# Pool engine's per-unit order of pixel pre-adds and weight normalisation in the attention pipeline

A Trainium2 kernel in raw Bass, reviewed for correctness before it was run.

## The reference

~~~python
import numpy as np
import jax
import jax.numpy as jnp
def _softmax(x, axis=-1):
    return jax.nn.softmax(x, axis=axis)
def _gelu(x):
    return jax.nn.gelu(x, approximate=True)
def _silu(x):
    return jax.nn.silu(x)
def _sigmoid(x):
    return jax.nn.sigmoid(x)
def _layernorm(x, axis=-1, eps=1e-05):
    m = jnp.mean(x, axis=axis, keepdims=True)
    v = jnp.var(x, axis=axis, keepdims=True)
    return (x - m) / jnp.sqrt(v + eps)
def _scatter_add(tgt, idx, src, axis=0):
    return tgt.at[idx].add(src)
def _segment_sum(src, seg, n):
    return jax.ops.segment_sum(src, seg, n)
kernel_name = 'mk_vit_tower_postln_d1_tok_img256_r4_67c5bc'
def setup_inputs(seed: int=0):
    np.random.seed(seed)
    _w = jnp.asarray
    def _rec_inputs():
        import jax
        import jax.numpy as jnp
        _rk = jax.random.key(seed)
        x = -0.000125008 + 0.999885 * jax.random.normal(jax.random.fold_in(_rk, 1), (64, 64, 64, 64), jnp.float32)
        return x
    x = _rec_inputs()
    def _L0_tok_setup():
        import jax, jax.numpy as jnp
        import numpy as np
        B, C, H, W = (32, 64, 64, 64)
        STRIDE, HEADS = (4, 8)
        def _ln(x, w, b):
            mu = x.mean(-1, keepdims=True)
            var = ((x - mu) ** 2).mean(-1, keepdims=True)
            return (x - mu) * jax.lax.rsqrt(var + 1e-05) * w + b
        key = jax.random.key(seed)
        ks = jax.random.split(key, 4)
        return {'features': jax.random.normal(ks[0], (B, C, H, W), dtype=jnp.float32), 'ln_q_w': jnp.ones((C,), jnp.float32), 'ln_q_b': jnp.zeros((C,), jnp.float32), 'Wq': jax.random.normal(ks[1], (C, C), dtype=jnp.float32) * 0.02, 'ln_kv_w': jnp.ones((C,), jnp.float32), 'ln_kv_b': jnp.zeros((C,), jnp.float32), 'Wkv': jax.random.normal(ks[2], (2 * C, C), dtype=jnp.float32) * 0.02, 'proj_w': jax.random.normal(ks[3], (C, C), dtype=jnp.float32) * 0.02, 'proj_b': jnp.zeros((C,), jnp.float32), 'conv_stride': STRIDE, 'num_heads': HEADS}
    _L0_tok_all = _L0_tok_setup()
    _L0_tok_in = {k: v for k, v in _L0_tok_all.items() if k in ('ln_q_w', 'ln_q_b', 'Wq', 'ln_kv_w', 'ln_kv_b', 'Wkv', 'proj_w', 'proj_b')}
    del _L0_tok_all
    def _L0_attn_setup():
        import jax, jax.numpy as jnp
        import numpy as np
        from jax import lax
        def _solve_im(u, a, W_B, b_B, dt):
            s = 1.0 / (1.0 + dt * dt * a)
            Bu = jnp.einsum('bnq,pq->bnp', u, W_B) + b_B
            f_x = dt * s * Bu
            f_z = dt * dt * s * Bu
            dsa = dt * s * a
            ds = dt * s
            def step(carry, f):
                x, z = carry
                fx, fz = f
                x_new = s * x - dsa * z + fx
                z_new = ds * x + s * z + fz
                return ((x_new, z_new), z_new)
            Bsz, _, q = u.shape
            init = (jnp.zeros((Bsz, q), u.dtype), jnp.zeros((Bsz, q), u.dtype))
            _, z_t = lax.scan(step, init, (jnp.moveaxis(f_x, 1, 0), jnp.moveaxis(f_z, 1, 0)))
            return jnp.moveaxis(z_t, 0, 1)
        def _reference_tuple_inner(u, a, W_B, b_B, W_C, b_C, W_D, b_D):
            N = u.shape[1]
            dt = 1.0 / N
            y = _solve_im(u, a, W_B, b_B, dt)
            x = jnp.einsum('bnq,pq->bnp', y, W_C) + b_C + (jnp.einsum('bnq,pq->bnp', u, W_D) + b_D)
            x = jax.nn.gelu(x, approximate=False)
            out = x * jax.nn.sigmoid(x) + u
            return (out, y)
        key = jax.random.key(seed)
        ks = jax.random.split(key, 8)
        B, N, q = (16, 1024, 64)
        sc = float(1.0 / np.sqrt(q))
        return {'u': jax.random.normal(ks[0], (B, N, q), jnp.float32), 'a': jax.random.normal(ks[1], (q,), jnp.float32), 'W_B': jax.random.normal(ks[2], (q, q), jnp.float32) * sc, 'b_B': jax.random.normal(ks[3], (q,), jnp.float32) * sc, 'W_C': jax.random.normal(ks[4], (q, q), jnp.float32) * sc, 'b_C': jax.random.normal(ks[5], (q,), jnp.float32) * sc, 'W_D': jax.random.normal(ks[6], (q, q), jnp.float32) * sc, 'b_D': jax.random.normal(ks[7], (q,), jnp.float32) * sc}
    _L0_attn_all = _L0_attn_setup()
    _L0_attn_in = {k: v for k, v in _L0_attn_all.items() if k in ('a', 'W_B', 'b_B', 'W_C', 'b_C', 'W_D', 'b_D')}
    del _L0_attn_all
    def _L0_ffn_setup():
        import jax, jax.numpy as jnp
        import numpy as np
        B, A = (1024, 8)
        IN, OUT = (64, 64)
        SH1, SH2 = (64, 128)
        EH1, EH2 = (128, 64)
        E, TOPK = (4, 2)
        def _shared_mlp(x, W1, b1, W2, b2, W3, b3):
            h = jax.nn.relu(x @ W1 + b1)
            h = jax.nn.relu(h @ W2 + b2)
            return h @ W3 + b3
        def _experts_mlp(x, eW1, eb1, eW2, eb2, eW3, eb3):
            h = jax.nn.relu(jnp.einsum('baf,efh->ebah', x, eW1) + eb1[:, None, None, :])
            h = jax.nn.relu(jnp.einsum('ebah,ehg->ebag', h, eW2) + eb2[:, None, None, :])
            o = jnp.einsum('ebag,ego->ebao', h, eW3) + eb3[:, None, None, :]
            return jnp.moveaxis(o, 0, -1)
        key = jax.random.key(seed)
        ks = jax.random.split(key, 16)
        s = 0.05
        return {'x': jax.random.normal(ks[0], (B, A, IN), jnp.float32), 'sW1': jax.random.normal(ks[1], (IN, SH1), jnp.float32) * s, 'sb1': jnp.zeros((SH1,), jnp.float32), 'sW2': jax.random.normal(ks[2], (SH1, SH2), jnp.float32) * s, 'sb2': jnp.zeros((SH2,), jnp.float32), 'sW3': jax.random.normal(ks[3], (SH2, OUT), jnp.float32) * s, 'sb3': jnp.zeros((OUT,), jnp.float32), 'eW1': jax.random.normal(ks[4], (E, IN, EH1), jnp.float32) * s, 'eb1': jnp.zeros((E, EH1), jnp.float32), 'eW2': jax.random.normal(ks[5], (E, EH1, EH2), jnp.float32) * s, 'eb2': jnp.zeros((E, EH2), jnp.float32), 'eW3': jax.random.normal(ks[6], (E, EH2, OUT), jnp.float32) * s, 'eb3': jnp.zeros((E, OUT), jnp.float32), 'gW': jax.random.normal(ks[7], (IN, E), jnp.float32) * s, 'gb': jnp.zeros((E,), jnp.float32)}
    _L0_ffn_all = _L0_ffn_setup()
    _L0_ffn_in = {k: v for k, v in _L0_ffn_all.items() if k in ('sW1', 'sb1', 'sW2', 'sb2', 'sW3', 'sb3', 'eW1', 'eb1', 'eW2', 'eb2', 'eW3', 'eb3', 'gW', 'gb')}
    del _L0_ffn_all
    return {'x': x, 'L0_tok_ln_q_w': _L0_tok_in['ln_q_w'], 'L0_tok_ln_q_b': _L0_tok_in['ln_q_b'], 'L0_tok_Wq': _L0_tok_in['Wq'], 'L0_tok_ln_kv_w': _L0_tok_in['ln_kv_w'], 'L0_tok_ln_kv_b': _L0_tok_in['ln_kv_b'], 'L0_tok_Wkv': _L0_tok_in['Wkv'], 'L0_tok_proj_w': _L0_tok_in['proj_w'], 'L0_tok_proj_b': _L0_tok_in['proj_b'], 'L0_attn_a': _L0_attn_in['a'], 'L0_attn_W_B': _L0_attn_in['W_B'], 'L0_attn_b_B': _L0_attn_in['b_B'], 'L0_attn_W_C': _L0_attn_in['W_C'], 'L0_attn_b_C': _L0_attn_in['b_C'], 'L0_attn_W_D': _L0_attn_in['W_D'], 'L0_attn_b_D': _L0_attn_in['b_D'], 'L0_ffn_sW1': _L0_ffn_in['sW1'], 'L0_ffn_sb1': _L0_ffn_in['sb1'], 'L0_ffn_sW2': _L0_ffn_in['sW2'], 'L0_ffn_sb2': _L0_ffn_in['sb2'], 'L0_ffn_sW3': _L0_ffn_in['sW3'], 'L0_ffn_sb3': _L0_ffn_in['sb3'], 'L0_ffn_eW1': _L0_ffn_in['eW1'], 'L0_ffn_eb1': _L0_ffn_in['eb1'], 'L0_ffn_eW2': _L0_ffn_in['eW2'], 'L0_ffn_eb2': _L0_ffn_in['eb2'], 'L0_ffn_eW3': _L0_ffn_in['eW3'], 'L0_ffn_eb3': _L0_ffn_in['eb3'], 'L0_ffn_gW': _L0_ffn_in['gW'], 'L0_ffn_gb': _L0_ffn_in['gb']}
def reference(x, L0_tok_ln_q_w, L0_tok_ln_q_b, L0_tok_Wq, L0_tok_ln_kv_w, L0_tok_ln_kv_b, L0_tok_Wkv, L0_tok_proj_w, L0_tok_proj_b, L0_attn_a, L0_attn_W_B, L0_attn_b_B, L0_attn_W_C, L0_attn_b_C, L0_attn_W_D, L0_attn_b_D, L0_ffn_sW1, L0_ffn_sb1, L0_ffn_sW2, L0_ffn_sb2, L0_ffn_sW3, L0_ffn_sb3, L0_ffn_eW1, L0_ffn_eb1, L0_ffn_eW2, L0_ffn_eb2, L0_ffn_eW3, L0_ffn_eb3, L0_ffn_gW, L0_ffn_gb):
    import jax
    import jax.numpy as jnp
    def _L0_tok_ref(features, ln_q_w, ln_q_b, Wq, ln_kv_w, ln_kv_b, Wkv, proj_w, proj_b, conv_stride, num_heads):
        import jax, jax.numpy as jnp
        import numpy as np
        B, C, H, W = (32, 64, 64, 64)
        STRIDE, HEADS = (4, 8)
        def _ln(x, w, b):
            mu = x.mean(-1, keepdims=True)
            var = ((x - mu) ** 2).mean(-1, keepdims=True)
            return (x - mu) * jax.lax.rsqrt(var + 1e-05) * w + b
        s = conv_stride
        b, c, hh, ww = features.shape
        h, w = (hh // s, ww // s)
        hw, n, d = (h * w, s * s, c // num_heads)
        scale = c ** (-0.5)
        x = features.reshape(b, c, h, s, w, s)
        reduce_feats = x.mean((3, 5)).reshape(b, c, hw).transpose(0, 2, 1)
        unf = x.transpose(0, 1, 2, 4, 3, 5).reshape(b, c, hw, n).transpose(0, 2, 3, 1)
        q = _ln(reduce_feats, ln_q_w, ln_q_b) @ Wq.T
        q = q.reshape(b, hw, num_heads, d).transpose(0, 2, 1, 3)
        kv = _ln(unf, ln_kv_w, ln_kv_b) @ Wkv.T
        kv = kv.reshape(b, hw, n, 2, num_heads, d).transpose(3, 0, 4, 1, 2, 5)
        k, v = (kv[0], kv[1])
        attn = jax.nn.softmax(jnp.einsum('bhpd,bhpnd->bhpn', q * scale, k), axis=-1)
        aggre = jnp.einsum('bhpn,bhpnd->bhpd', attn, v)
        aggre = aggre.transpose(0, 2, 1, 3).reshape(b, hw, c)
        return reduce_feats + aggre @ proj_w.T + proj_b
    def _L0_attn_ref(u, a, W_B, b_B, W_C, b_C, W_D, b_D):
        import jax, jax.numpy as jnp
        import numpy as np
        from jax import lax
        def _solve_im(u, a, W_B, b_B, dt):
            s = 1.0 / (1.0 + dt * dt * a)
            Bu = jnp.einsum('bnq,pq->bnp', u, W_B) + b_B
            f_x = dt * s * Bu
            f_z = dt * dt * s * Bu
            dsa = dt * s * a
            ds = dt * s
            def step(carry, f):
                x, z = carry
                fx, fz = f
                x_new = s * x - dsa * z + fx
                z_new = ds * x + s * z + fz
                return ((x_new, z_new), z_new)
            Bsz, _, q = u.shape
            init = (jnp.zeros((Bsz, q), u.dtype), jnp.zeros((Bsz, q), u.dtype))
            _, z_t = lax.scan(step, init, (jnp.moveaxis(f_x, 1, 0), jnp.moveaxis(f_z, 1, 0)))
            return jnp.moveaxis(z_t, 0, 1)
        def _reference_tuple_inner(u, a, W_B, b_B, W_C, b_C, W_D, b_D):
            N = u.shape[1]
            dt = 1.0 / N
            y = _solve_im(u, a, W_B, b_B, dt)
            x = jnp.einsum('bnq,pq->bnp', y, W_C) + b_C + (jnp.einsum('bnq,pq->bnp', u, W_D) + b_D)
            x = jax.nn.gelu(x, approximate=False)
            out = x * jax.nn.sigmoid(x) + u
            return (out, y)
        return _reference_tuple_inner(u, a, W_B, b_B, W_C, b_C, W_D, b_D)[0]
    def _L0_ffn_ref(x, sW1, sb1, sW2, sb2, sW3, sb3, eW1, eb1, eW2, eb2, eW3, eb3, gW, gb):
        import jax, jax.numpy as jnp
        import numpy as np
        B, A = (1024, 8)
        IN, OUT = (64, 64)
        SH1, SH2 = (64, 128)
        EH1, EH2 = (128, 64)
        E, TOPK = (4, 2)
        def _shared_mlp(x, W1, b1, W2, b2, W3, b3):
            h = jax.nn.relu(x @ W1 + b1)
            h = jax.nn.relu(h @ W2 + b2)
            return h @ W3 + b3
        def _experts_mlp(x, eW1, eb1, eW2, eb2, eW3, eb3):
            h = jax.nn.relu(jnp.einsum('baf,efh->ebah', x, eW1) + eb1[:, None, None, :])
            h = jax.nn.relu(jnp.einsum('ebah,ehg->ebag', h, eW2) + eb2[:, None, None, :])
            o = jnp.einsum('ebag,ego->ebao', h, eW3) + eb3[:, None, None, :]
            return jnp.moveaxis(o, 0, -1)
        all_out = _experts_mlp(x, eW1, eb1, eW2, eb2, eW3, eb3)
        shared = _shared_mlp(x, sW1, sb1, sW2, sb2, sW3, sb3)
        gates = jax.nn.softmax(x @ gW + gb, axis=-1)
        topv, topi = jax.lax.top_k(gates, TOPK)
        topw = jax.nn.softmax(topv, axis=-1)
        sel = jnp.take_along_axis(all_out, topi[:, :, None, :], axis=-1)
        gated = jnp.sum(sel * topw[:, :, None, :], axis=-1)
        return shared + gated
    h = _L0_tok_ref(x, L0_tok_ln_q_w, L0_tok_ln_q_b, L0_tok_Wq, L0_tok_ln_kv_w, L0_tok_ln_kv_b, L0_tok_Wkv, L0_tok_proj_w, L0_tok_proj_b, 4, 8)
    h = _layernorm(h + _L0_attn_ref(h, L0_attn_a, L0_attn_W_B, L0_attn_b_B, L0_attn_W_C, L0_attn_b_C, L0_attn_W_D, L0_attn_b_D), axis=-1)
    h = _layernorm(h + _L0_ffn_ref(h, L0_ffn_sW1, L0_ffn_sb1, L0_ffn_sW2, L0_ffn_sb2, L0_ffn_sW3, L0_ffn_sb3, L0_ffn_eW1, L0_ffn_eb1, L0_ffn_eW2, L0_ffn_eb2, L0_ffn_eW3, L0_ffn_eb3, L0_ffn_gW, L0_ffn_gb), axis=-1)
    return h
_drawn_inputs = setup_inputs
def setup_inputs(seed=0):
    import zlib
    import numpy as np
    out = dict(_drawn_inputs(seed))
    spreads = {'L0_tok_ln_q_w': (1.0, 0.6),
     'L0_tok_ln_q_b': (0.0, 2.0),
     'L0_tok_ln_kv_w': (1.0, 0.6),
     'L0_tok_ln_kv_b': (0.0, 0.661),
     'L0_tok_proj_b': (0.0, 0.1),
     'L0_ffn_sb1': (0.0, 0.722),
     'L0_ffn_sb2': (0.0, 0.1),
     'L0_ffn_sb3': (0.0, 0.1),
     'L0_ffn_eb1': (0.0, 0.8),
     'L0_ffn_eb2': (0.0, 0.545),
     'L0_ffn_eb3': (0.0, 0.1),
     'L0_ffn_gb': (0.0, 0.306)}
    factors = {'L0_tok_Wq': 45.527, 'L0_attn_a': 8.0, 'L0_attn_W_B': 3.605, 'L0_ffn_eW1': 2.771}
    for name, (base, spread) in spreads.items():
        noise = np.random.default_rng([zlib.crc32(name.encode()), seed]).standard_normal(out[name].shape)
        drawn = base * np.exp(spread * noise) if base else spread * noise
        out[name] = jnp.asarray(drawn.astype(out[name].dtype))
    for name, factor in factors.items():
        out[name] = (out[name] * factor).astype(out[name].dtype)
    return out
~~~

## The kernel before

This version passed the check below.

Parts that the change does not touch are left out, as marked.

~~~python
from contextlib import ExitStack
import numpy as np
import concourse.bass as bass
from concourse import mybir
ALU = mybir.AluOpType
ACT = mybir.ActivationFunctionType
AX = mybir.AxisListType
F32 = mybir.dt.float32
F32R = mybir.dt.float32r
P = 128
B, C, H, W = 64, 64, 64, 64
S = 4
N_PIX = S * S
HEADS = 8
D = C // HEADS
HW = (H // S) * (W // S)
PAIRS = B // 2
UNITS = PAIRS
PX = H * W
PT = HW // 2
CH = 512
NC = PX // 2 // CH
G32 = HW // 8
E = 4
NF = 4
DT = 1.0 / HW
L = 16
NCK = HW // L
EPS = 1e-5
ITERS = PAIRS // 2
G = 2 * HW // P
K_ONES, K_CEN, K_EYE, K_IND, K_AVG, K_UP, K_EPS, K_SEL, K_END = 0, 128, 256, 384, 448, 512, 528, 529, 1041
V_LNQW, V_LNQB, V_LNKW, V_LNKB, V_PROJB, V_A, V_BB, V_BC, V_BD, N_VEC = range(10)
T_RAW, T_PROJ, T_VEC, T_END = 0, 384, 512, 512 + N_VEC
# ... lines 35 to 37 left out
LOW = 32
N_ROUTE = LOW + 2 * E
SV_A, SV_S, SV_NM, SV_F, SV_FB, SV_CD, SV_NS, SV_G, N_SV = range(9)
N_COEFS = 17 + 4 * 4
HP = PAIRS * HW // 2
HS = HP // L
N_PIECE = HP // CH
Q = HS // 2
N_BLOCK, STEPS = 4, L // 4
STORE = 16
VALUE_ORDER = (0, 2, 1, 3)
N_PRE = 4
N_SUM = N_PIX - N_PRE
N_RES = 4
# ... lines 52 to 73 left out
def build(nc, t):
    ctx = ExitStack()
    with ctx:
        def sb(name, *shape):
            return ctx.enter_context(nc.sbuf_tensor("sb_" + name, list(shape), F32))
        def sem(name):
            return ctx.enter_context(nc.semaphore(name))
        ring = [ctx.enter_context(nc.psum_tensor(f"ring{i}", [P, 2, CH], F32)) for i in range(2)]
        qp = ctx.enter_context(nc.psum_tensor("qp", [P, 2, CH], F32))
        bank_sq = ctx.enter_context(nc.psum_tensor("bank_sq", [P, CH], F32))
        bank_ms = ctx.enter_context(nc.psum_tensor("bank_ms", [P, CH], F32))
# ... lines 85 to 114 left out
        with (nc.sbuf_tensor("sb_prodv", [P, 2, N_PIX, PT], F32) as prodv,
              nc.sbuf_tensor("sb_rows", [P, 2 * NC, N_PIX // 2, G32], F32) as rows):
            pass
        exact = ctx.enter_context(nc.sbuf_tensor("sb_exact", [P, H_END], F32R))
        b3_low = ctx.enter_context(nc.sbuf_tensor("sb_b3_low", [P, P], F32R))
        route = ctx.enter_context(nc.sbuf_tensor("sb_route", [P, CH], F32R))
        parts_q = ctx.enter_context(nc.sbuf_tensor("sb_parts_q", [P, 2, CH], F32R))
# ... lines 122 to 299 left out
        out_v = arena[:, HP + L * C:HP + 2 * L * C].rearrange("p (j n) -> p j n", j=L)
        vel = xsq[:, 0:CH]
        zalt = xsq[:, CH:CH + HS]
        valt = xsq[:, CH + HS:CH + 2 * HS]
        jump_tmp = (xsq[:, 5 * CH:5 * CH + HS], xsq[:, 5 * CH + HS:5 * CH + 2 * HS])
        zin = xsq[:, 2 * CH:3 * CH]
        vin = xsq[:, 3 * CH:4 * CH]
        def at(j):
            return slice(j * HS, (j + 1) * HS)
        def piece(n, size=CH):
            return slice(n * size, (n + 1) * size)
        def tokens_at(h, n, steps):
            return hT[:, :].rearrange("p (j n) -> p j n", j=L)[:, n * steps:(n + 1) * steps, h * HS:(h + 1) * HS]
        def block_of(a, b, s):
            return a.rearrange("p (j n) -> p j n", j=L)[:, STEPS * b:STEPS * (b + 1), s * Q:(s + 1) * Q]
        def by_step(bank):
            return bank.rearrange("p (j n) -> p j n", j=STEPS)
        def tokens_in(i):
            return tokens_at(i // N_PIECE, i % N_PIECE, 2)
        def tokens_of(g):
            return slice((g % 2) * HS + (g // 2) * P, (g % 2) * HS + (g // 2 + 1) * P)
        bank_cen, bank_var, bank_base = banks[3], banks[4], banks[5]
        bank_sum = banks[7]
        mix_banks = banks[0:3] + banks[6:7] + [bank_sum, bank_var]
        RING, SIDE = 4, 2
        order, place, uses, turn = {}, {}, [0] * (RING + 2), [0]
        def book(*use, side=None):
            if side is None:
                bank = turn[0] % RING
                turn[0] += 1
            else:
                bank = RING + side
            order[use] = len(order)
            place[use] = bank, uses[bank]
            uses[bank] += 1
        for i in range(ITERS + 1):
            if i < ITERS:
                book("shared1", i)
                for e in range(E):
                    for m in range(2):
                        book("expert1", i, e, m, side=m if e == SIDE else None)
                for m in range(2):
                    book("shared2", i, m)
            if i >= 1:
                for n in range(4):
                    book("spread", i - 1, n)
            if i < ITERS:
                for n in range(4):
                    book("expert2", i, n)
        def bank_of(*use):
            return mix_banks[place[use][0]]
        def wait_made(eng, *use):
            eng.wait_ge(ring_mm, order[use] + 1)
        def wait_taken(eng, *use):
            bank, earlier = place[use]
            eng.wait_ge(taken[bank], earlier + 1)
        def relu(eng, dst, bias, *use):
            wait_made(eng, *use)
            bank, done = bank_of(*use), taken[place[use][0]]
            if eng is nc.vector:
                eng.tensor_scalar(dst, bank[:, :], bias, 0.0, ALU.add, ALU.max).then_inc(done, 1)
            else:
                eng.activation(dst, bank[:, :], ACT.Relu, bias=bias).then_inc(done, 1)
        def relu_shared1(eng, i):
            if i >= 1:
                wait_made(eng, "shared2", i - 1, 1)
            relu(eng, h1s, ebias[:, 6:7], "shared1", i)
        def relu_expert1(eng, i, e, m):
            if i >= 1:
                wait_made(eng, "expert2", i - 1, 2 * (e // 2) + m)
            relu(eng, h1e[:, m, e], ebias[:, e:e + 1], "expert1", i, e, m)
        def relu_shared2(eng, i, m):
            if i >= 2:
                eng.wait_ge(sum_mm, i - 1)
            relu(eng, h2s[:, i % 2, m], ebias[:, 7:8], "shared2", i, m)
        def relu_expert2(eng, i, n):
            if i >= 1:
                wait_taken(eng, "spread", i - 1, n)
            relu(eng, h2e[:, n % 2, n // 2], ebias[:, 4 + n // 2:5 + n // 2], "expert2", i, n)
        def x_count(u, m):
            return (u - m) * 8 + (16 if m == 0 else 32)
        def first_patch_sums(eng, b):
            half = slice(b * NC, (b + 1) * NC)
            pix = x[:, 0].rearrange("p b c (n i) -> p (b c) n i", i=G32)[:, half]
            own = rows[:, half]
            done = [first_sums] * 4 if b == 0 else [sum8_ready, sum4_ready, sum2_ready, patch_summed]
            eng.wait_ge(*((x_first_half, 16) if b == 0 else (x_in[0], 16)))
            eng.tensor_tensor(own[:, :, :], pix[:, :, 0:8], pix[:, :, 8:16], ALU.add).then_inc(done[0], 1)
            eng.wait_ge(done[0], 1)
            eng.tensor_tensor(own[:, :, 0:4], own[:, :, 0:4], own[:, :, 4:8], ALU.add).then_inc(done[1], 1)
            eng.wait_ge(done[1], 2 if b == 0 else 1)
            eng.tensor_tensor(own[:, :, 0:2], own[:, :, 0:2], own[:, :, 2:4], ALU.add).then_inc(done[2], 1)
            eng.wait_ge(done[2], 3 if b == 0 else 1)
            eng.tensor_tensor(sum16[:, b * PT:(b + 1) * PT].rearrange("p (a i) -> p a i", i=G32), own[:, :, 0], own[:, :, 1],
                              ALU.add).then_inc(done[3], 1)
        def patch_sums_first(eng, u, m):
            eng.wait_ge(x_in[m], x_count(u, m))
            pix = x[:, m].rearrange("p b c (n i) -> p (b c) n i", i=G32)
            eng.wait_ge(patch_summed, u)
            eng.tensor_tensor(rows[:, :, :, :], pix[:, :, 0:8], pix[:, :, 8:16], ALU.add).then_inc(sum8_ready, 1)
        def patch_sums_rest(eng, u):
            eng.wait_ge(sum8_ready, u + 1)
            eng.tensor_tensor(rows[:, :, 0:4], rows[:, :, 0:4], rows[:, :, 4:8], ALU.add).then_inc(sum4_ready, 1)
            eng.wait_ge(sum4_ready, u + 1)
            eng.tensor_tensor(rows[:, :, 0:2], rows[:, :, 0:2], rows[:, :, 2:4], ALU.add).then_inc(sum2_ready, 1)
            eng.wait_ge(sum2_ready, u + 1)
            eng.wait_ge(mean_taken, 2 * u)
            eng.tensor_tensor(sum16[:, :].rearrange("p (a i) -> p a i", i=G32), rows[:, :, 0], rows[:, :, 1],
                              ALU.add).then_inc(patch_summed, 1)
        def by_group(a):
            return a.rearrange("p (a f k) -> p a f k", a=2, f=2)
        def in_order(a):
            return a.rearrange("p (f a k) -> p a f k", a=2, f=2)
        block = ctx.enter_context(nc.Block())
        @block.sync
        def _(sp):
            def load(u):
                m = u % NF
                for b in range(2):
                    sp.dma_start(x[:, m, b].rearrange("p c n -> p (c n)"),
                                 t["x"][u][:, b * (PX // 2):(b + 1) * (PX // 2)]
                                 ).then_inc(x_first_half if isinstance(u, int) and u == 0 and b == 0 else x_in[m], 16)
            def load_chunks(u, first):
                m = u % NF
                sp.wait_ge(values_mm, (u - NF) * NC + 2 * (first + 1))
                sp.dma_start(x[:, m, :, first::2, :], t["x"][u].rearrange("p (b c n) -> p b c n", b=2, c=NC)[:, :, first::2, :]
                             ).then_inc(x_in[m], 16)
            def spread_weights(u):
                sp.wait_ge(weights_ready, u + 1)
                for k in range(0, NC, 2):
                    sp.wait_ge(values_weighted, count(NC * (u - 1) + k + 2))
                    for i in range(2):
                        for c in VALUE_ORDER[k:k + 2]:
                            sp.dma_start(wbc[:, c, i, :],
                                         wgt[32 * c + i:32 * c + 32:2, None, :].to_broadcast([16, D, CH])
                                         ).then_inc(weights_spread[c], 16)
            sp.dma_start(tok_w[:, :], t["tok_w"]).then_inc(tok_in, 16)
            sp.dma_start(const[:, 0:K_SEL], t["const"][:, 0:K_SEL]).then_inc(const_in, 16)
            load(0)
            for u in range(1, NF):
                load(u)
            sp.dma_start(rest_w[:, :], t["rest_w"]).then_inc(rest_in, 16)
            sp.dma_start(const[:, K_SEL:K_END], t["const"][:, K_SEL:K_END]).then_inc(select_in, 16)
            spread_weights(0)
            for n in range(UNITS):
                if n + NF < UNITS:
                    load_chunks(n + NF, 0)
                if n + 1 < UNITS:
                    spread_weights(n + 1)
                if n + NF < UNITS:
                    load_chunks(n + NF, 1)
            def store(i, p):
                sp.wait_ge(out_ready, i + 1)
                sp.dma_start(t["out"][i], out_t[:, p].rearrange("p a n -> p (a n)")).then_inc(stored[p], 16)
            with sp.Fori(0, ITERS // 2) as k:
                for p in range(2):
                    store(2 * k + p, p)
            for p in range(2):
                sp.wait_ge(stored[p], STORE * (ITERS // 2))
        @block.gpsimd
        def _(pool):
            def scores_of(a):
                return a[:, :].rearrange("p (n i) -> p n i", i=G32)
            def by_patch(a):
                return a[:, None, :].to_broadcast([P, N_PIX, G32])
            def shift_scores(u):
                pool.wait_ge(score_max_ready, u + 1)
                pool.tensor_tensor(scores_of(score), scores_of(score), by_patch(smx), ALU.subtract).then_inc(scores_shifted, 1)
            def weigh_scores(u):
                pool.wait_ge(scores_exp, u + 1)
                for c in range(NC):
                    pool.wait_ge(weights_spread[c], 32 * u)
                pool.tensor_tensor(wgt[:, :], score[:, :], rstd[:, :], ALU.mult).then_inc(weights_raw, 1)
            def norm_scores(u):
                pool.wait_ge(weights_raw, u + 1)
                pool.wait_ge(inverse_sum_ready, u + 1)
                pool.tensor_tensor(scores_of(wgt), scores_of(wgt), by_patch(srz), ALU.mult).then_inc(weights_ready, 1)
            def add_pixels(u, k):
                c = VALUE_ORDER[k]
                pool.wait_ge(values_weighted, NC * u + k + 1)
                part = prodv[:, :, :, G32 * c:G32 * (c + 1)]
                pool.tensor_tensor(part[:, :, N_SUM - N_PRE:N_SUM], part[:, :, N_SUM - N_PRE:N_SUM], part[:, :, N_SUM:N_PIX],
                                   ALU.add).then_inc(pixels_added, 1)
            patch_sums_first(pool, 1, 1)
            patch_sums_rest(pool, 1)
            shift_scores(0)
            weigh_scores(0)
            norm_scores(0)
            def step(n, m):
                nxt = not isinstance(n, int) or n + 1 < UNITS
                nxt2 = not isinstance(n, int) or n + 2 < UNITS
                if nxt2:
                    patch_sums_first(pool, n + 2, (m + 2) % NF)
                    patch_sums_rest(pool, n + 2)
                if nxt:
                    shift_scores(n + 1)
                add_pixels(n, 0)
                if nxt:
                    weigh_scores(n + 1)
                add_pixels(n, 1)
                add_pixels(n, 2)
                if nxt:
                    norm_scores(n + 1)
                add_pixels(n, 3)
            pipeline(pool, step, UNITS)
            pool.wait_ge(rest_in, 16)
            pool.wait_ge(projected_mm, UNITS)
            pool.tensor_copy(exact[:, H_B3:H_SEL], b3).then_inc(weights_rounded, 1)
            pool.wait_ge(select_in, 16)
            pool.tensor_copy(exact[:, H_SEL:H_ONES], const[:, K_SEL:K_END]).then_inc(weights_rounded, 1)
            pool.tensor_copy(exact[:, H_ONES:H_END], const[:, K_ONES:K_CEN]).then_inc(weights_rounded, 1)
            pool.memset(route[:, :].bitcast(F32), 0.0).then_inc(route_cleared, 1)
            pool.wait_ge(weights_rounded, 3)
            pool.tensor_tensor(b3_low[:, :], b3, exact[:, H_B3:H_SEL].bitcast(F32), ALU.subtract).then_inc(weights_split, 1)
            def split_squares(i):
                if i > 1:
                    pool.wait_ge(gates_shifted, i)
                pool.wait_ge(centred_squared, i + 1)
                pool.wait_ge(norm_variance_mm, i)
                pool.tensor_tensor(parts_q[:, 0, :], sq3, one.to_broadcast([P, CH]), ALU.mult).then_inc(squares_high, 1)
                pool.wait_ge(squares_high, i)
                pool.tensor_tensor(parts_q[:, 1, :], sq3, parts_q[:, 0, :].bitcast(F32), ALU.subtract).then_inc(squares_split, 1)
            for i in range(1, ITERS):
                split_squares(i)
        @block.scalar
        def _(act):
            act.preload_act_table_set("natural_log_exp_and_others")
            def take_means(u, m):
                act.wait_ge(patch_summed, u + 1)
                if isinstance(u, int) and u == 0:
                    act.wait_ge(first_sums, 4)
                act.activation(means[:, m, 0, :], sum16[:, :], ACT.Copy, scale=1.0 / N_PIX).then_inc(mean_taken, 1)
                act.activation(means[:, m, 1, :], sum16[:, :], ACT.Square, scale=1.0 / N_PIX).then_inc(mean_taken, 1)
            def q_square(u):
                act.wait_ge(query_mm, u + 1)
                act.wait_ge(q_log_ready, u)
                act.activation(qstat[:, :, :], qp[:, :, 0:PT], ACT.Square).then_inc(q_mean_squared, 1)
            def q_rstd(u):
                act.wait_ge(q_variance_ready, u + 1)
                act.activation(qstat[:, :, :], qstat[:, :, :], ACT.Ln, bias=eps).then_inc(q_log_ready, 1)
                act.wait_ge(q_log_ready, u + 1)
                act.wait_ge(q_scaled, u)
                act.activation(qrstd[:, :, :], qstat[:, :, :], ACT.Exp, scale=-0.5).then_inc(q_rstd_ready, 1)
            def query(u, m):
                act.wait_ge(q_scaled, u + 1)
                act.wait_ge(keys_times_q, count(NC * u - NC))
                act.activation(qbuf[:, m % 2], qraw[:, :, :], ACT.Identity,
                               scale=float(C) ** -0.5, bias=bqkv[:, 0:1]).then_inc(q_ready, 1)
            def squares(u, m, b):
                if isinstance(u, int) and u == 0:
                    act.wait_ge(*((x_first_half, 16) if b == 0 else (x_in[0], 16)))
                elif b == 0:
                    act.wait_ge(x_in[m], x_count(u, m))
                    act.wait_ge(pixel_square_mm, u)
                half = slice(b * (PX // 2), (b + 1) * (PX // 2))
                act.activation(xsq[:, half], x[:, m, b].rearrange("p c n -> p (c n)"), ACT.Square).then_inc(pixels_squared, 1)
            def pixel_mean(u):
                act.wait_ge(pixel_mean_mm, u + 1)
                act.wait_ge(rstd_ready, u)
                act.activation(vstat[:, :], bank_ms[:, :], ACT.Square).then_inc(mean_squared, 1)
            def pixel_rstd(u):
                act.wait_ge(variance_ready, u + 1)
                act.activation(vstat[:, :], vstat[:, :], ACT.Ln, bias=eps).then_inc(log_ready, 1)
                act.wait_ge(log_ready, u + 1)
                act.wait_ge(weights_raw, u)
                act.activation(rstd[:, :], vstat[:, :], ACT.Exp, scale=-0.5).then_inc(rstd_ready, 1)
            def expo(u):
                act.wait_ge(scores_shifted, u + 1)
                act.activation(score[:, :], score[:, :], ACT.Exp).then_inc(scores_exp, 1)
            act.wait_ge(setup_mm, 1)
            act.activation(wqkv[:, :, :].rearrange("p a n -> p (a n)"), banks[0][:, 0:3 * P], ACT.Copy).then_inc(weights_centred, 1)
            squares(0, 0, 0)
            squares(0, 0, 1)
            take_means(0, 0)
            act.wait_ge(const_in, 16)
            q_square(0)
            q_rstd(0)
            act.wait_ge(biases_ready, 2)
            query(0, 0)
            pixel_mean(0)
            pixel_rstd(0)
            squares(1, 1, 0)
            squares(1, 1, 1)
            take_means(1, 1)
            expo(0)
            q_square(1)
            q_rstd(1)
            pixel_mean(1)
            query(1, 1)
            def scale_out():
                act.wait_ge(rest_in, 16)
                act.wait_ge(coefs, N_COEFS)
                act.wait_ge(values_mm, NC * (UNITS - 2))
                for o, dst in enumerate((out_z, out_v)):
                    for j in range(L):
                        act.activation(dst[:, j], out_mat, ACT.Copy, scale=cz[:, j + 1, o:o + 1]).then_inc(scaled_out, 1)
            def forcing(h):
                act.wait_ge(coefs, N_COEFS)
                for b in range(N_BLOCK):
                    act.wait_ge(drive_mm, N_BLOCK * h + b + 1)
                    for i in range(2):
                        act.activation(block_of(z[h], b, i), by_step(drive_bank(h, b, i)), ACT.Identity,
                                       scale=sv[:, SV_F:SV_F + 1], bias=sv[:, SV_FB:SV_FB + 1]).then_inc(force_ready, 1)
            def step(n, m):
                nxt = not isinstance(n, int) or n + 1 < UNITS
                nxt2 = not isinstance(n, int) or n + 2 < UNITS
                if not nxt:
                    forcing(0)
                if nxt2:
                    squares(n + 2, (m + 2) % NF, 0)
                    squares(n + 2, (m + 2) % NF, 1)
                if nxt:
                    pixel_rstd(n + 1)
                if nxt and not nxt2:
                    scale_out()
                if nxt2:
                    take_means(n + 2, (m + 2) % NF)
                if nxt:
                    expo(n + 1)
                if nxt2:
                    q_square(n + 2)
                    q_rstd(n + 2)
                    query(n + 2, m)
                    pixel_mean(n + 2)
            pipeline(act, step, UNITS)
            forcing(1)
            def norm_sq(i):
                act.wait_ge(centred_mm, i + 1)
                act.wait_ge(norm_variance_mm, i)
                act.wait_ge(squares_split, count(i - 1))
                act.activation(sq3, bank_cen[:, :], ACT.Square).then_inc(centred_squared, 1)
            def silu(h, n):
                a = z[h][:, piece(n, HP // N_RES)]
                act.activation(a, a, ACT.Silu).then_inc(silu_ready, 1)
            for h in range(2):
                act.preload_act_table(ACT.Gelu)
                for b in range(N_BLOCK):
                    act.wait_ge(mixed_mm, N_BLOCK * h + b + 1)
                    for s in range(2):
                        act.activation(block_of(z[h], b, s), by_step(banks[2 * b + s]), ACT.Gelu,
                                       bias=sv[:, SV_CD:SV_CD + 1]).then_inc(gelu_ready, 1)
                if h == 0:
                    act.preload_act_table(ACT.Silu)
                    act.wait_ge(gelu_ready, N_PIECE)
                    for n in range(N_RES):
                        silu(0, n)
            norm_sq(0)
            act.preload_act_table_set("natural_log_exp_and_others")
            def norm_rstd(i):
                act.wait_ge(norm_variance_mm, i + 1)
                act.wait_ge(normed_ready, i)
                act.activation(ln3, bank_var[:, :], ACT.Ln, bias=eps).then_inc(norm_log_ready, 1)
                act.wait_ge(norm_log_ready, i + 1)
                act.activation(ln3, ln3, ACT.Exp, scale=-0.5).then_inc(norm_rstd_ready, 1)
            def out_sq(i):
                act.wait_ge(out_rows_mm, i + 1)
                act.wait_ge(out_square_sum, i)
                act.activation(ysq, bank_base[:, :], ACT.Square).then_inc(out_squared, 1)
            def out_rstd(i):
                act.wait_ge(out_square_sum, i + 1)
                act.activation(y8[:, 0, :], y8[:, 0, :], ACT.Ln, scale=1.0 / C, bias=eps).then_inc(out_log_ready, 1)
                act.wait_ge(out_log_ready, i + 1)
                act.wait_ge(out_ready, i)
                act.activation(y8[:, 1, :], y8[:, 0, :], ACT.Exp, scale=-0.5).then_inc(out_rstd_ready, 1)
            def copy_logits(i):
                act.wait_ge(logits_mm, i + 1)
                act.wait_ge(logits_turned, i)
                act.activation(lg_rows, bank_var[:, 0:P], ACT.Copy).then_inc(logits_copied, 1)
            def exp_logits(i):
                act.wait_ge(logits_shifted, i + 1)
                act.activation(lgx, lgx, ACT.Exp).then_inc(logits_exp, 1)
            def exp_gates(i):
                act.wait_ge(gates_shifted, i + 1)
                act.activation(pick, pick, ACT.Exp).then_inc(gates_exp, 1)
            norm_rstd(0)
            act.preload_act_table(ACT.Silu)
            act.wait_ge(gelu_ready, 2 * N_PIECE)
            silu(1, 0)
            copy_logits(0)
            relu_shared1(act, 0)
            silu(1, 1)
            relu_expert1(act, 0, 0, 0)
            norm_sq(1)
            silu(1, 2)
            relu_expert1(act, 0, 1, 0)
            silu(1, 3)
            relu_expert1(act, 0, 2, 0)
            act.preload_act_table_set("natural_log_exp_and_others")
            exp_logits(0)
            norm_rstd(1)
            exp_gates(0)
            for i in range(ITERS + 2):
                live, ahead, behind = i < ITERS, i + 1 < ITERS, i >= 2
                if i > 0:
                    if live:
                        copy_logits(i)
                        relu_shared1(act, i)
                    if ahead:
                        norm_sq(i + 1)
                    if live:
                        exp_logits(i)
                    if behind:
                        out_sq(i - 2)
                    if live:
# ... lines 704 to 1051 left out
        def _(dve):
# ... lines 1053 to 1203 left out
            EARLY, BEFORE_TOKENS = 5, 9
# ... lines 1205 to 1404 left out
_OUT = (B, HW, C)
# ... lines 1406 to 1451 left out
def kernel(**inputs):
# ... lines 1453 to 1462 left out
    t = {n: nc.dram_tensor(n, v.shape, F32, kind="ExternalInput").ap() for n, v in arrays.items()}
    t["out"] = nc.dram_tensor("out", (ITERS, P, 4 * P), F32, kind="ExternalOutput").ap()
# ... lines 1465 to 1468 left out
~~~

## The change

For each unit, the Pool engine folds the last four weighted pixels of a value chunk onto the four before them, so the pixel sum that follows handles 12 pixels instead of 16. The change shortens Pool's share of this work in the steady loop. It also moves `norm_scores(n + 1)` up, so the next unit's softmax weights are ready earlier and the sync queue can start spreading them sooner.

~~~diff
--- before.py
+++ after.py
@@ -496,12 +496,11 @@
                 add_pixels(n, 0)
                 if nxt:
                     weigh_scores(n + 1)
                 add_pixels(n, 1)
-                add_pixels(n, 2)
                 if nxt:
                     norm_scores(n + 1)
-                add_pixels(n, 3)
+                add_pixels(n, 2)
             pipeline(pool, step, UNITS)
             pool.wait_ge(rest_in, 16)
             pool.wait_ge(projected_mm, UNITS)
             pool.tensor_copy(exact[:, H_B3:H_SEL], b3).then_inc(weights_rounded, 1)
~~~

## The check

The check is the build for the chip, then a run in the instruction-level simulator with its race detector on. The run must end, and the outputs must be finite and agree with the reference within bounds. The ways it can end:

A. it passes
B. a data race: two accesses to the same memory (SBUF, PSUM or DRAM) that nothing orders, a PSUM bank conflict among them
C. a semaphore race: a wait that different increments can meet, or an increment or clear that is not ordered with a wait and can change what the wait sees
D. deadlock or hang: instructions wait on each other for ever, whether the build finds the cycle, the simulator stops, or the run times out
E. NaN or inf turns up in an output or on the way
F. wrong values: finite, but they differ from the reference by more than the check allows
G. a read of memory that was never written or still holds another tile's data, or an access out of bounds
H. the build refuses the kernel: no space, an operand or instruction that the hardware rules do not allow, or a check of the builder such as low-precision accumulation
I. the chip stops the program with an error

## The review, before the run

**Chunk coverage (highest risk).** `add_pixels(u, k)` works on chunk `c = VALUE_ORDER[k]` with `VALUE_ORDER = (0, 2, 1, 3)`. Before, `step` called it for k = 0, 1, 2, 3. After, it calls it for 0, 1, 2 only, so columns 96..127 of `prodv` (c = 3) are never folded. The constants `N_PRE = 4` and `N_SUM = 12` are unchanged. No other hunk moves the fold to another engine, and the omitted code is stated to be untouched.

**Count of `pixels_added`.** The only visible increment is `.then_inc(pixels_added, 1)` in `add_pixels`.
- It gave 4 per unit, which is 128 over `UNITS = PAIRS = 32`. It now gives 3 per unit, which is 96.
- The consumer of the folded `prodv` is not printed. In the version that passed, it had to be ordered after Pool's write to chunk 3. That likely means a wait reaching `NC * u + 4` per unit, and 128 for the last unit.
- After the change nothing raises the semaphore past 96.

**Where it stops.** Suppose the consumer waits per chunk for `4u + k + 1`.
- Unit 0, k = 3 needs 4. That is now `add_pixels(1, 0)`, which waits for `values_weighted >= 5`. If unit 1's values are issued only after unit 0's sums, the run stops here.
- If the pipeline runs ahead, the lag still grows by one per unit. Unit 3, k = 0 needs 13, which is now `add_pixels(4, 0)`, and that waits for `values_weighted >= 17`.
- That count means the weighted product of unit 4, chunk 0 has been written. `prodv` has no unit index (`prodv[:, :, :, G32 * c:G32 * (c + 1)]`), so the write would overwrite unit 3, chunk 0, which its reader has not consumed.
- The producer must wait for that reader, the reader waits for Pool, and Pool waits for the producer. The cycle closes by unit 3 at the latest.
- If the consumer waits once per unit, the last wait of 128 against 96 is still impossible.

After the loop, `pool.wait_ge(projected_mm, UNITS)` holds Pool until every unit is projected. The projection needs the missing sums, so no later Pool code can release it.

No value of `pixels_added` is now reached earlier than before, and some are never reached. Waits on it become stricter and admit no earlier access. One engine increments it in program order, so no second increment source can meet a wait.

**Could it finish with wrong values?** That needs a consumer with no wait on chunk 3's fold. The race detector would have rejected such a consumer in the earlier version, unless something else, such as a wait on a later Pool instruction, ordered it after the fold. If one existed, chunk 3 would lose pixels 12..15 of every patch and the values would be wrong.

**`norm_scores` moved before `add_pixels(n, 2)`.** It waits for `weights_raw` and `inverse_sum_ready` at u + 1. It still follows `weigh_scores(n + 1)`, which first waits on all four `weights_spread[c]` at `32 * u`, so `wgt` is not overwritten while the earlier spread DMAs read it. It already preceded one `add_pixels` of the same unit. The DVE order behind `inverse_sum_ready` is not shown, so a small extra risk of a wait cycle remains.

**Spread DMAs.** `spread_weights` waits on `weights_ready` and on `values_weighted`, not on `pixels_added`. Each channel still gets two increments of 16 per unit, which matches `32 * u`.

**Patch sums and score shift.** `patch_sums_first`, `patch_sums_rest` and `shift_scores` keep their order and counts.

**Shapes, dtypes, space.** No operand, allocation or instruction form is new. The remaining folds use the same slices, and Pool touches SBUF only. The build has nothing new to refuse.

**Numerics and uninitialised reads.** No new read is introduced. Chunk 3 would hold finite, unfolded products.

The least trusted place is the set of `add_pixels` calls in Pool's `step`, against waits still sized for NC = 4 folds per unit.

Chances: A 1%, B 2%, C 1%, D 92%, E 0.5%, F 2.5%, G 0.5%, H 0.5%, I 0%.

Forecast: D.

## The result

The version deadlocked.

~~~text
DeadlockException: Deadlock detected!
simulate(): machine quiescent with 43 timeline(s) still parked — deadlock:
  core 0 I-1146: parked on SemWait { wait: SyncWait { sync_type: semaphore, id: 139, ant_name: Some("scores_shifted"), wait_mode: sem_ge_imm, wait_value: Some(3), wait_reg: None }, receive_overhead_ns: 8 }
  core 0 I-1148: parked on DeviceAcquire { device: Engine { engine: Activation, component: WAIT_STAGE }, role: OTHER, parts: DeviceParts { mask: 65535, mode: 0 } }
  core 0 I-2682: parked on DeviceAcquire { device: Engine { engine: PE, component: WAIT_STAGE }, role: OTHER, parts: DeviceParts { mask: 65535, mode: 0 } }
  core 0 I-2682: parked on SemWait { wait: SyncWait { sync_type: semaphore, id: 151, ant_name: Some("pixels_added"), wait_mode: sem_ge_imm, wait_value: Some(4), wait_reg: None }, receive_overhead_ns: 29 }
  core 0 I-2683: parked on DeviceAcquire { device: Engine { engine: PE, component: WAIT_STAGE }, role: OTHER, parts: DeviceParts { mask: 65535, mode: 0 } }
  core 0 I-2684: parked on DeviceAcquire { device: Engine { engine: PE, component: WAIT_STAGE }, role: OTHER, parts: DeviceParts { mask: 65535, mode: 0 } }
  core 0 I-2685: parked on DeviceAcquire { device: Engine { engine: PE, component: WAIT_STAGE }, role: OTHER, parts: DeviceParts { mask: 65535, mode: 0 } }
  core 0 I-2686: parked on DeviceAcquire { device: Engine { engine: PE, component: WAIT_STAGE }, role: OTHER, parts: DeviceParts { mask: 65535, mode: 0 } }
  core 0 I-2687: parked on DeviceAcquire { device: Engine { engine: PE, component: WAIT_STAGE }, role: OTHER, parts: DeviceParts { mask: 65535, mode: 0 } }
  core 0 I-2688: parked on DeviceAcquire { device: Engine { engine: PE, component: WAIT_STAGE }, role: OTHER, parts: DeviceParts { mask: 65535, mode: 0 } }
  core 0 I-2689: parked on DeviceAcquire { device: Engine { engine: PE, component: WAIT_STAGE }, role: OTHER, parts: DeviceParts { mask: 65535, mode: 0 } }
  core 0 I-2690: parked on DeviceAcquire { device: Engine { engine: PE, component: ISSUE_QUEUE }, role: OTHER, parts: DeviceParts { mask: 65535, mode: 0 } }
  core 0 I-616: parked on SemWait { wait: SyncWait { sync_type: semaphore, id: 138, ant_name: Some("score_max_ready"), wait_mode: sem_ge_imm, wait_value: Some(3), wait_reg: None }, receive_overhead_ns: 35 }
  core 0 I-618: parked on DeviceAcquire { device: Engine { engine: Pool, component: WAIT_STAGE }, role: OTHER, parts: DeviceParts { mask: 65535, mode: 0 } }
  core 0 I-622: parked on DeviceAcquire { device: Engine { engine: Pool, component: WAIT_STAGE }, role: OTHER, parts: DeviceParts { mask: 65535, mode: 0 } }
[cut]
~~~

## The repair

A later version passed the same check. Against the failing version:

~~~diff
--- before.py
+++ after.py
@@ -494,18 +494,19 @@
                 if nxt:
                     shift_scores(n + 1)
                 add_pixels(n, 0)
                 if nxt:
                     weigh_scores(n + 1)
                 add_pixels(n, 1)
                 if nxt:
                     norm_scores(n + 1)
                 add_pixels(n, 2)
+                add_pixels(n, 3)
             pipeline(pool, step, UNITS)
             pool.wait_ge(rest_in, 16)
             pool.wait_ge(projected_mm, UNITS)
             pool.tensor_copy(exact[:, H_B3:H_SEL], b3).then_inc(weights_rounded, 1)
             pool.wait_ge(select_in, 16)
             pool.tensor_copy(exact[:, H_SEL:H_ONES], const[:, K_SEL:K_END]).then_inc(weights_rounded, 1)
             pool.tensor_copy(exact[:, H_ONES:H_END], const[:, K_ONES:K_CEN]).then_inc(weights_rounded, 1)
             pool.memset(route[:, :].bitcast(F32), 0.0).then_inc(route_cleared, 1)
             pool.wait_ge(weights_rounded, 3)
~~~

## Why

**The fault.** The change deletes `add_pixels(n, 3)` from Pool's `step`. Each `add_pixels` call waits for `values_weighted` at `NC * u + k + 1`, folds four pixels of one chunk and ends in `.then_inc(pixels_added, 1)`. `NC` is 4096 // 2 // 512 = 4, so a unit used to add 4 to `pixels_added` and now adds 3. Chunk 3, the last entry of `VALUE_ORDER`, is never folded.

The waits stayed sized for four. The tool shows I-2682, grouped with PE entries, parked on `pixels_added` with `wait_value: Some(4)`.

**Pool in code order** (taking `pipeline`, which is left out, to call `step` for n = 0, 1, 2 in turn):
- `step(0)` ends with `add_pixels(0, 0)`, `weigh_scores(1)`, `add_pixels(0, 1)`, `norm_scores(1)`, `add_pixels(0, 2)`. `pixels_added` is then 3.
- `step(1)` runs the patch sums of unit 3, then `shift_scores(2)`, and only after that `add_pixels(1, 0)`, which would be the fourth increment.
- `shift_scores(2)` waits for `score_max_ready` at u + 1 = 3. This is the wait on which I-616 is parked. I-618 and I-622, close behind it in number, are parked on acquiring Pool's wait stage.

**The Activation engine agrees.** I-1146 is parked on `scores_shifted` at 3, which is `expo(2)` in its `step(1)`. Earlier in that same step `take_means(3)` waits for `patch_summed` at 4. So Pool had finished `patch_sums_rest(3)`, which lies after its three folds of unit 0. `expo(2)` waits for Pool's `shift_scores(2)`.

**Who waits for whom.** PE's wait for 4 needs `add_pixels(1, 0)`. That call stands behind `shift_scores(2)` in Pool's program. `shift_scores(2)` needs the third `score_max_ready`. In the version that passed, `add_pixels(0, 3)` stood before `shift_scores(2)`, so the fourth increment did not depend on unit 2's score maximum.

**The repair.** The one added line, `add_pixels(n, 3)`, removes the fault. It restores four increments per unit and puts unit 0's fourth ahead of `shift_scores(2)`. It also folds chunk 3 again, so it cures the fault and does not merely satisfy a count. It leaves `norm_scores(n + 1)` ahead of `add_pixels(n, 2)`, and that version passed. The earlier place of `norm_scores` therefore did not cause the deadlock.

Lowering the waits to 3 would not be an equal repair. Chunk 3's last four pixels would stay unfolded, and its sum would have to cover all 16 (not run).

**Not settled.** The code that raises `score_max_ready` and PE's own order are left out, and the log is cut. That unit 2's scores need PE work queued behind I-2682 fits the report, but no printed line shows it. Whether later waits would reach 128 is likewise inferred from the four folds per unit.

## On a chip

It would hang on a chip as well: the waits and increments are in the program, Pool's queue is in order and PE's matmuls stay in program order (the Trainium skill's page "TensorE: Matmul & The Clock Gate"; PE may pull only weight loads ahead), and the missing increment does not depend on timing. The Trainium skill's page "Debugging Trainium Hangs" lists an unsatisfiable set of semaphore waits among the usual causes of a kernel hang; the rest is read from the code and the report, and no chip run is shown.

## The review in hindsight

The forecast was right. The deciding step was the count: "It gave 4 per unit, which is 128 over `UNITS = PAIRS = 32`. It now gives 3 per unit, which is 96", set against a consumer that must have been ordered after chunk 3's fold. It also named the first value at risk, "Unit 0, k = 3 needs 4", which is the value in the report.

One detail was off. The review put the holder at `add_pixels(1, 0)` and its wait for `values_weighted >= 5`, and offered a slower cycle by unit 3. Pool stopped earlier, at `shift_scores(2)`, which `step(1)` runs before `add_pixels(1, 0)`.

The review closed `shift_scores` with "keep their order and counts", which is true of those calls. The printed body of `step` shows that once the fourth fold is gone, unit 0's fourth increment falls behind that call. The separate judgement that moving `norm_scores` was safe held up: the repaired version keeps the move and passed.

## What to carry to other kernels

When a change drops or merges a call that ends in a semaphore increment, count the increments per trip again and compare them with the waits in every other engine. Cumulative waits of the form `N * u + k + 1` do not shrink with the call. Then find which later call now supplies the missing count and read every wait in front of it in that engine's program, because the stall can come at a call the change never touched. Where one edit both removes and moves calls, judge each separately: here the move was harmless and the removal was the fault.
